# Prologue rework of the fused attention and quantised FFN kernel: weight quantisation shared between two engines, input loads reordered, and the Vector engine's set-up interleaved with the first pipeline steps

A Trainium2 kernel in raw Bass, reviewed for correctness before it was run.

## The reference

~~~python
import numpy as np
import jax
import jax.numpy as jnp
def _softmax(x, axis=-1):
    return jax.nn.softmax(x, axis=axis)
def _gelu(x):
    return jax.nn.gelu(x, approximate=True)
def _silu(x):
    return jax.nn.silu(x)
def _sigmoid(x):
    return jax.nn.sigmoid(x)
def _layernorm(x, axis=-1, eps=1e-05):
    m = jnp.mean(x, axis=axis, keepdims=True)
    v = jnp.var(x, axis=axis, keepdims=True)
    return (x - m) / jnp.sqrt(v + eps)
def _scatter_add(tgt, idx, src, axis=0):
    return tgt.at[idx].add(src)
def _segment_sum(src, seg, n):
    return jax.ops.segment_sum(src, seg, n)
kernel_name = 'mk_xattn_ffn_d1_seqx_r2_3bedf5'
def setup_inputs(seed: int=0):
    np.random.seed(seed)
    _w = jnp.asarray
    def _rec_inputs():
        import jax
        import jax.numpy as jnp
        _rk = jax.random.key(seed)
        x = -0.0005207 + 1.001 * jax.random.normal(jax.random.fold_in(_rk, 1), (4, 2048, 512), jnp.float32)
        _lenS = 2048 - jax.random.randint(jax.random.fold_in(_rk, 7), (4,), 0, max(1, 2048 // 4) + 1, jnp.int32)
        _lenS2 = 154 - jax.random.randint(jax.random.fold_in(_rk, 8), (4,), 0, max(1, 154 // 4) + 1, jnp.int32)
        _ctx_1024P = jax.random.normal(jax.random.fold_in(_rk, 11), (4, 16, 512), jnp.float32)
        _ctx_1024c = jax.random.dirichlet(jax.random.fold_in(_rk, 511), 0.3 * jnp.ones((16,), jnp.float32), (4, 154))
        _ctx_1024t = jnp.einsum('bsk,bkd->bsd', _ctx_1024c, _ctx_1024P)
        _ctx_1024t = _ctx_1024t * jax.lax.rsqrt(jnp.mean(jnp.square(_ctx_1024t)) + 1e-12) * 0.953939
        ctx_1024 = -5.72187e-05 + 0.999849 * (_ctx_1024t + 0.3 * jax.random.normal(jax.random.fold_in(_rk, 611), (4, 154, 512), jnp.float32))
        return (x, ctx_1024)
    x, ctx_1024 = _rec_inputs()
    def _L0_xattn_setup():
        import jax, jax.numpy as jnp
        import numpy as np
        key = jax.random.key(seed)
        ks = jax.random.split(key, 5)
        b, n_q, n_kv = (16, 128, 2048)
        query_dim, context_dim, heads, dim_head = (512, 512, 16, 64)
        inner = heads * dim_head
        x = jax.random.normal(ks[0], (b, n_q, query_dim), dtype=jnp.float32)
        context = jax.random.normal(ks[1], (b, n_kv, context_dim), dtype=jnp.float32)
        Wq = jax.random.normal(ks[2], (query_dim, inner), dtype=jnp.float32) * query_dim ** (-0.5)
        Wkv = jax.random.normal(ks[3], (context_dim, 2 * inner), dtype=jnp.float32) * context_dim ** (-0.5)
        Wout = jax.random.normal(ks[4], (inner, query_dim), dtype=jnp.float32) * inner ** (-0.5)
        bout = jnp.zeros((query_dim,), dtype=jnp.float32)
        return {'x': x, 'context': context, 'Wq': Wq, 'Wkv': Wkv, 'Wout': Wout, 'bout': bout}
    _L0_xattn_all = _L0_xattn_setup()
    _L0_xattn_in = {k: v for k, v in _L0_xattn_all.items() if k in ('Wq', 'Wkv', 'Wout', 'bout')}
    del _L0_xattn_all
    def _L0_ffn_setup():
        import jax, jax.numpy as jnp
        import numpy as np
        EPS = 1e-05
        def act_quant(x):
            scale = 127.0 / jnp.clip(jnp.max(jnp.abs(x), axis=-1, keepdims=True), EPS, None)
            xq = jnp.clip(jnp.round(x * scale), -128.0, 127.0)
            return (xq, scale)
        def weight_quant(w):
            scale = 1.0 / jnp.clip(jnp.mean(jnp.abs(w)), EPS, None)
            wq = jnp.clip(jnp.round(w * scale), -1.0, 1.0)
            return (wq, scale)
        def qlinear(x, w, b):
            xq, sx = act_quant(x)
            wq, sw = weight_quant(w)
            y = jnp.einsum('bsd,hd->bsh', xq, wq) / (sx * sw)
            return y + b
        def layernorm(x, gamma, beta):
            mu = jnp.mean(x, axis=-1, keepdims=True)
            var = jnp.mean(jnp.square(x - mu), axis=-1, keepdims=True)
            return (x - mu) * jax.lax.rsqrt(var + EPS) * gamma + beta
        key = jax.random.key(seed)
        ks = jax.random.split(key, 6)
        dim, hidden = (512, 2048)
        B, S = (4, 1024)
        x = jax.random.normal(ks[0], (B, S, dim), dtype=jnp.float32)
        w1 = jax.random.normal(ks[1], (hidden, dim), dtype=jnp.float32) * (1.0 / np.sqrt(dim))
        b1 = jnp.zeros((hidden,), dtype=jnp.float32)
        w2 = jax.random.normal(ks[2], (dim, hidden), dtype=jnp.float32) * (1.0 / np.sqrt(hidden))
        b2 = jnp.zeros((dim,), dtype=jnp.float32)
        gamma = jnp.ones((dim,), dtype=jnp.float32)
        beta = jnp.zeros((dim,), dtype=jnp.float32)
        return {'x': x, 'w1': w1, 'b1': b1, 'w2': w2, 'b2': b2, 'gamma': gamma, 'beta': beta}
    _L0_ffn_all = _L0_ffn_setup()
    _L0_ffn_in = {k: v for k, v in _L0_ffn_all.items() if k in ('w1', 'b1', 'w2', 'b2', 'gamma', 'beta')}
    del _L0_ffn_all
    return {'x': x, 'ctx_1024': ctx_1024, 'L0_xattn_Wq': _L0_xattn_in['Wq'], 'L0_xattn_Wkv': _L0_xattn_in['Wkv'], 'L0_xattn_Wout': _L0_xattn_in['Wout'], 'L0_xattn_bout': _L0_xattn_in['bout'], 'L0_ffn_w1': _L0_ffn_in['w1'], 'L0_ffn_b1': _L0_ffn_in['b1'], 'L0_ffn_w2': _L0_ffn_in['w2'], 'L0_ffn_b2': _L0_ffn_in['b2'], 'L0_ffn_gamma': _L0_ffn_in['gamma'], 'L0_ffn_beta': _L0_ffn_in['beta']}
def reference(x, ctx_1024, L0_xattn_Wq, L0_xattn_Wkv, L0_xattn_Wout, L0_xattn_bout, L0_ffn_w1, L0_ffn_b1, L0_ffn_w2, L0_ffn_b2, L0_ffn_gamma, L0_ffn_beta):
    import jax
    import jax.numpy as jnp
    def _L0_xattn_ref(x, context, Wq, Wkv, Wout, bout):
        import jax, jax.numpy as jnp
        import numpy as np
        heads, dim_head = (16, 64)
        b, n_q, _ = x.shape
        n_kv = context.shape[1]
        scale = dim_head ** (-0.5)
        q = x @ Wq
        kv = context @ Wkv
        k, v = jnp.split(kv, 2, axis=-1)
        def split_heads(t):
            bb, n, _ = t.shape
            return t.reshape(bb, n, heads, dim_head).transpose(0, 2, 1, 3)
        q, k, v = map(split_heads, (q, k, v))
        i_idx = jnp.arange(n_q)[:, None]
        j_idx = jnp.arange(n_kv)[None, :]
        mask = j_idx % n_q == i_idx
        sim = jnp.einsum('bhid,bhjd->bhij', q, k) * scale
        max_neg = -jnp.finfo(sim.dtype).max
        sim = jnp.where(mask[None, None, :, :], sim, max_neg)
        attn = jax.nn.softmax(sim, axis=-1)
        out = jnp.einsum('bhij,bhjd->bhid', attn, v)
        out = out.transpose(0, 2, 1, 3).reshape(b, n_q, heads * dim_head)
        return out @ Wout + bout
    def _L0_ffn_ref(x, w1, b1, w2, b2, gamma, beta):
        import jax, jax.numpy as jnp
        import numpy as np
        EPS = 1e-05
        def act_quant(x):
            scale = 127.0 / jnp.clip(jnp.max(jnp.abs(x), axis=-1, keepdims=True), EPS, None)
            xq = jnp.clip(jnp.round(x * scale), -128.0, 127.0)
            return (xq, scale)
        def weight_quant(w):
            scale = 1.0 / jnp.clip(jnp.mean(jnp.abs(w)), EPS, None)
            wq = jnp.clip(jnp.round(w * scale), -1.0, 1.0)
            return (wq, scale)
        def qlinear(x, w, b):
            xq, sx = act_quant(x)
            wq, sw = weight_quant(w)
            y = jnp.einsum('bsd,hd->bsh', xq, wq) / (sx * sw)
            return y + b
        def layernorm(x, gamma, beta):
            mu = jnp.mean(x, axis=-1, keepdims=True)
            var = jnp.mean(jnp.square(x - mu), axis=-1, keepdims=True)
            return (x - mu) * jax.lax.rsqrt(var + EPS) * gamma + beta
        h = layernorm(x, gamma, beta)
        h = qlinear(h, w1, b1)
        h = jax.nn.gelu(h, approximate=False)
        out = qlinear(h, w2, b2)
        return out
    x = x + _L0_xattn_ref(_layernorm(x, axis=-1), ctx_1024, L0_xattn_Wq, L0_xattn_Wkv, L0_xattn_Wout, L0_xattn_bout)
    x = x + _L0_ffn_ref(_layernorm(x, axis=-1), L0_ffn_w1, L0_ffn_b1, L0_ffn_w2, L0_ffn_b2, L0_ffn_gamma, L0_ffn_beta)
    return x
_drawn_inputs = setup_inputs
def setup_inputs(seed=0):
    import zlib
    import numpy as np
    out = dict(_drawn_inputs(seed))
    spreads = {'L0_xattn_bout': (0.0, 0.1),
     'L0_ffn_b1': (0.0, 0.1),
     'L0_ffn_b2': (0.0, 0.1),
     'L0_ffn_gamma': (1.0, 0.2),
     'L0_ffn_beta': (0.0, 0.307)}
    factors = {}
    for name, (base, spread) in spreads.items():
        noise = np.random.default_rng([zlib.crc32(name.encode()), seed]).standard_normal(out[name].shape)
        drawn = base * np.exp(spread * noise) if base else spread * noise
        out[name] = jnp.asarray(drawn.astype(out[name].dtype))
    for name, factor in factors.items():
        out[name] = (out[name] * factor).astype(out[name].dtype)
    return out
~~~

## The kernel before

This version passed the check below.

~~~python
import concourse.bass as bass
from concourse import mybir
from contextlib import ExitStack
FP32 = mybir.dt.float32
BF16 = mybir.dt.bfloat16
I16 = mybir.dt.int16
ALU = mybir.AluOpType
ACT = mybir.ActivationFunctionType
AX = mybir.AxisListType
P = 128
B, S, D = 4, 2048, 512
HID = 2048
KV = 154
INNER = 1024
T = B * S // P
KD, KH, KI = D // P, HID // P, INNER // P
HALF = HID // 2
BODY = 8
TURNS = T // BODY
TAIL = KV - P
NB = B * (TAIL + 1)
WELEMS = HID * D
EPS = 1e-5
QMAX = 127.0
OFFSET = 2 ** 14
ROUND = 1.5 * 2 ** 23
MAGIC = ROUND + OFFSET
def block_program(nc, x, ctxT, wvT, wout, bout, w1T, b1, w2T, b2, gamma, beta, out, tail_rows):
    es = ExitStack()
    with es:
        def sb(name, shape, dt=FP32):
            return es.enter_context(nc.sbuf_tensor(name, shape, dt))
        def ps(name, shape, dt=FP32):
            return es.enter_context(nc.psum_tensor(name, shape, dt))
        def sem(name):
            return es.enter_context(nc.semaphore(name))
        w1q = sb("w1q", [P, KD, HID], BF16)
        w2q = sb("w2q", [P, KH, D], BF16)
        gamma_b = sb("gamma_b", [P, D])
        beta_b = sb("beta_b", [P, D])
        b2_b = sb("b2_b", [P, D])
        bout_b = sb("bout_b", [P, D])
        b1_b = sb("b1_b", [P, HID])
        attn = sb("attn", [P, 4 * B, D])
        ident = sb("ident", [P, P], BF16)
        x1 = sb("x1", [P, 8, D])
        xb = sb("xb", [P, 8, D])
        hx = sb("hx", [P, 4, D])
        xqT = sb("xqT", [P, 2, KD, P], BF16)
        hid = sb("hid", [P, 2, HID])
        hround = sb("hround", [P, 2, HID])
        hqT = sb("hqT", [P, 2, KH, P], BF16)
        y = sb("y", [P, 4, D])
        stat6 = sb("stat6", [P, 8, 6])
        mv = sb("mv", [P, 8, 2])
        var_e = sb("var_e", [P, 8])
        rstd = sb("rstd", [P, 8])
        xmax = sb("xmax", [P, 8])
        xstep = sb("xstep", [P, 8])
        xscale = sb("xscale", [P, 8])
        xdeq = sb("xdeq", [P, 8])
        hmax = sb("hmax", [P, 8])
        hstep = sb("hstep", [P, 8])
        hscale = sb("hscale", [P, 8])
        hdeq = sb("hdeq", [P, 8])
        neg_half = sb("neg_half", [P, 1])
        flat = xb[:, :, :].rearrange("p r n -> p (r n)")
        ctx = flat[:, 0:KD * B * KV].rearrange("p (k n) -> p k n", k=KD)
        ctx_tail = flat[:, KD * B * KV:KD * (B * KV + NB)]\
            .rearrange("p (k n) -> p k n", k=KD)
        raw = sb("raw", [P, 2 * KI, D])
        wv_raw, wout_raw = raw[:, 0:KI, :], raw[:, KI:2 * KI, :]
        w2_raw = raw[:, :, :].rearrange("p k n -> p (k n)")
        w1_raw = [hid, hround]
        wvo = hqT[:, :, :, :].rearrange("p a k n -> p (a k n)").bitcast(FP32)\
            .rearrange("p (k n) -> p k n", k=KD)
        tail_out = y[0:NB, 0, :]
        wpart = sb("wpart", [P, 2, 16])
        wsum = sb("wsum", [P, 2])
        wmean = sb("wmean", [P, 2])
        wscale = sb("wscale", [P, 2])
        ones = sb("ones", [P, P])
        p_ffn1 = ps("p_ffn1", [P, HID])
        p_hT = ps("p_hT", [P, KH, P], BF16)
        p_xT = ps("p_xT", [P, KD, 2 * P], BF16)
        p_y = ps("p_y", [P, D])
        p_wsum = p_hT[:, :, :].rearrange("p k n -> p (k n)").bitcast(FP32)
        ins_loaded = [sem(f"ins_loaded{i}") for i in range(KI)]
        ctx_loaded = sem("ctx_loaded")
        w1_loaded = [sem(f"w1_loaded{k}") for k in range(2)]
        w2_loaded = [sem(f"w2_loaded{k}") for k in range(4)]
        vec_loaded = sem("vec_loaded")
        b1_loaded = sem("b1_loaded")
        ones_set, ident_set = sem("ones_set"), sem("ident_set")
        wvo_done, wvo_copied = sem("wvo_done"), sem("wvo_copied")
        ctx_means, tail_gathered = sem("ctx_means"), sem("tail_gathered")
        attn_done, attn_copied = sem("attn_done"), sem("attn_copied")
        tail_stored = sem("tail_stored")
        attn_spread = [sem(f"attn_spread{b}") for b in range(B)]
        wparts_done = [sem(f"wparts_done{j}") for j in range(2)]
        wsum_done = [sem(f"wsum_done{j}") for j in range(2)]
        wtotal_done = [sem(f"wtotal_done{j}") for j in range(2)]
        wmean_done = [sem(f"wmean_done{j}") for j in range(2)]
        wscale_done = [sem(f"wscale_done{j}") for j in range(2)]
        wround_done = [sem(f"wround_done{j}") for j in range(2)]
        wclip_done = [sem(f"wclip_done{j}") for j in range(2)]
        wq_ready = [sem(f"wq_ready{j}") for j in range(2)]
        x_loaded = [sem(f"x_loaded{r}") for r in range(8)]
        x1_ready, xb_ready = sem("x1_ready"), sem("xb_ready")
        bn_done, stats_ready = sem("bn_done"), sem("stats_ready")
        var_e_done, rstd_ready = sem("var_e_done"), sem("rstd_ready")
        xstd_done, xgamma_done, xnormed = sem("xstd_done"), sem("xgamma_done"), sem("xnormed")
        xmax_done, xstep_done, xscale_ready = sem("xmax_done"), sem("xstep_done"), sem("xscale_ready")
        xdeq_ready, xround_done = sem("xdeq_ready"), sem("xround_done")
        xT_done, xqT_ready = sem("xT_done"), sem("xqT_ready")
        ffn1_done, bias_done, gelu_done = sem("ffn1_done"), sem("bias_done"), sem("gelu_done")
        hmax_done, hstep_done, hscale_ready = sem("hmax_done"), sem("hstep_done"), sem("hscale_ready")
        hdeq_ready, hround_done = sem("hdeq_ready"), sem("hround_done")
        hT_done, hqT_ready = sem("hT_done"), sem("hqT_ready")
        ffn2_done, y_ready = sem("ffn2_done"), sem("y_ready")
        y_stored = [sem(f"y_stored{r}") for r in range(4)]
        def col(t, c):
            return t[:, c % 8:c % 8 + 1]
        def live(i, c, ahead):
            return not isinstance(i, int) or 0 <= BODY * i + c + ahead < T
        def run(eng, step):
            for c in range(BODY - 6, BODY):
                step(-1, c)
            for c in range(BODY):
                step(0, c)
            with eng.Fori(1, TURNS - 1) as i:
                for c in range(BODY):
                    step(i, c)
            for c in range(BODY):
                step(TURNS - 1, c)
            for c in range(3):
                step(TURNS, c)
        block = es.enter_context(nc.Block())
        @block.sync
        def _(sp):
            for k in range(KI):
                sp.dma_start(wv_raw[:, k, :], wvT[k * P:(k + 1) * P, :]).then_inc(ins_loaded[k], 16)
            sp.dma_start(bout_b[:, :], bout.partition_broadcast(P)).then_inc(vec_loaded, 16)
            for k in range(2):
                for h in range(2):
                    sp.dma_start(w1_raw[k][:, h, :], w1T[(2 * k + h) * P:(2 * k + h + 1) * P, :])\
                        .then_inc(w1_loaded[k], 16)
            for v, t in ((gamma_b, gamma), (beta_b, beta), (b2_b, b2)):
                sp.dma_start(v[:, :], t.partition_broadcast(P)).then_inc(vec_loaded, 16)
            for t in range(2):
                sp.dma_start(x1[:, t, :], x[t * P:(t + 1) * P, :]).then_inc(x_loaded[t], 16)
            sp.dma_start(b1_b[:, :], b1.partition_broadcast(P)).then_inc(b1_loaded, 16)
            sp.wait_ge(wvo_done, 4)
            for k in range(4):
                sp.dma_start(raw[:, 4 * k:4 * k + 4, :],
                             w2T[k * 4 * P:(k + 1) * 4 * P, :].rearrange("(k p) n -> p k n", p=P))\
                    .then_inc(w2_loaded[k], 16)
            sp.wait_ge(attn_copied, 1)
            sp.dma_start(tail_rows, tail_out).then_inc(tail_stored, 16)
            sp.wait_ge(tail_stored, 16)
            for b in range(B):
                mean = tail_rows[B * TAIL + b, :]
                sp.dma_start(attn[0:TAIL, 4 * b + 1, :], tail_rows[b * TAIL:(b + 1) * TAIL, :])\
                    .then_inc(attn_spread[b], 16)
                sp.dma_start(attn[TAIL:P, 4 * b + 1, :], mean.partition_broadcast(P - TAIL))\
                    .then_inc(attn_spread[b], 16)
                for r in (2, 3):
                    sp.dma_start(attn[:, 4 * b + r, :], mean.partition_broadcast(P))\
                        .then_inc(attn_spread[b], 16)
            def step(i, c):
                s = BODY * i + c
                if live(i, c, 8):
                    if live(i, c, 0):
                        sp.wait_ge(xb_ready, s + 1)
                    sp.dma_start(x1[:, c, :], x[bass.ds((s + 8) * P, P), :]).then_inc(x_loaded[c], 16)
                if live(i, c, -3):
                    sp.wait_ge(y_ready, s - 2)
                    sp.dma_start(out[bass.ds((s - 3) * P, P), :], y[:, (c - 3) % 4, :])\
                        .then_inc(y_stored[(c - 3) % 4], 16)
            run(sp, step)
            for r in range(4):
                sp.wait_ge(y_stored[r], 16 * (T // 4))
        @block.gpsimd
        def _(pool):
            pool.memset(ones[:, :], 1.0).then_inc(ones_set, 1)
            pool.memset(neg_half[:, :], -0.5).then_inc(ones_set, 1)
            pool.memset(ident[:, :], 0.0).then_inc(ident_set, 1)
            pool.wait_ge(ident_set, 1)
            pool.affine_select(out=ident[:, :], in_=ident[:, :], compare_op=ALU.not_equal, fill=1.0,
                               base=0, pattern=[[-1, P]], channel_multiplier=1).then_inc(ident_set, 1)
            pool.wait_ge(ones_set, 2)
            pool.wait_ge(attn_copied, 2)
            pool.wait_ge(attn_spread[0], 64)
            def step(i, c):
                s = BODY * i + c
                if live(i, c, 1):
                    pool.wait_ge(xscale_ready, s + 2)
                    if not live(i, c, 0):
                        pool.wait_ge(wmean_done[0], 1)
                    pool.tensor_tensor(col(xdeq, c + 1), col(xstep, c + 1), wmean[:, 0:1], ALU.mult)\
                        .then_inc(xdeq_ready, 1)
                    h = hx[:, (c + 1) % 4, :]
                    pool.tensor_scalar(h, h, col(xscale, c + 1), MAGIC, ALU.mult, ALU.add)\
                        .then_inc(xround_done, 1)
                n, r = i + (c + 6) // BODY, (c + 6) % BODY
                if live(i, c, -2):
                    pool.wait_ge(hstep_done, s - 1)
                    if not live(i, c, -3):
                        pool.wait_ge(wmean_done[1], 1)
                if live(i, c, 6):
                    pool.wait_ge(x_loaded[r], 16 * (n + 1))
                if live(i, c, 4):
                    pool.wait_ge(stats_ready, s + 5)
                if live(i, c, -2):
                    pool.tensor_tensor(col(hdeq, c - 2), col(hstep, c - 2), wmean[:, 1:2], ALU.mult)\
                        .then_inc(hdeq_ready, 1)
                if live(i, c, 6):
                    at = 2 * n + r if r < 2 else 4 * (n // 2) + 2
                    if isinstance(i, int):
                        a = attn[:, at, :]
                    else:
                        a = attn[:, bass.ds(at, 1), :].rearrange("p a n -> p (a n)")
                    pool.tensor_tensor(x1[:, r, :], x1[:, r, :], a, ALU.add).then_inc(x1_ready, 1)
                if live(i, c, 4):
                    pool.tensor_scalar(col(var_e, c + 4), mv[:, (c + 4) % 8, 1:2], 1.0 + EPS, EPS * EPS,
                                       ALU.mult, ALU.add).then_inc(var_e_done, 1)
                    pool.wait_ge(var_e_done, s + 5)
                    pool.tensor_tensor(col(rstd, c + 4), col(var_e, c + 4), neg_half[:, :], ALU.pow)\
                        .then_inc(rstd_ready, 1)
                if live(i, c, 2):
                    if not live(i, c, 1):
                        pool.wait_ge(vec_loaded, 64)
                        pool.wait_ge(attn_copied, 1 + B)
                        for b in range(1, B):
                            pool.wait_ge(attn_spread[b], 64)
                    pool.wait_ge(xstd_done, s + 3)
                    if live(i, c, -6):
                        pool.wait_ge(y_ready, s - 5)
                    pool.tensor_tensor(xb[:, (c + 2) % 8, :], x1[:, (c + 2) % 8, :], b2_b[:, :], ALU.add)\
                        .then_inc(xb_ready, 1)
                if live(i, c, 3):
                    h = hx[:, (c + 3) % 4, :]
                    pool.wait_ge(xstd_done, s + 4)
                    if not live(i, c, 2):
                        pool.wait_ge(vec_loaded, 64)
                    pool.tensor_tensor(h, h, gamma_b[:, :], ALU.mult).then_inc(xgamma_done, 1)
                    pool.wait_ge(xgamma_done, s + 4)
                    pool.tensor_tensor(h, h, beta_b[:, :], ALU.add).then_inc(xnormed, 1)
            run(pool, step)
        @block.scalar
        def _(act):
            for k in range(KI):
                act.dma_start(wout_raw[:, k, :], wout[k * P:(k + 1) * P, :]).then_inc(ins_loaded[k], 16)
            act.dma_start(ctx[:, :, :], ctxT.rearrange("(k p) n -> p k n", p=P)).then_inc(ctx_loaded, 16)
            for m in range(KD):
                act.wait_ge(wvo_done, m + 1)
                nc.scalar.activation(wvo[:, m, :], p_ffn1[:, m * D:(m + 1) * D], ACT.Copy)\
                    .then_inc(wvo_copied, 1)
            def quantise(j, pieces, targets):
                act.wait_ge(wscale_done[j], 1)
                for n, w in enumerate(pieces):
                    nc.scalar.activation(w, w, ACT.Copy, scale=wscale[:, j:j + 1], bias=ROUND)\
                        .then_inc(wround_done[j], 1)
                for n, (w, q) in enumerate(zip(pieces, targets)):
                    act.wait_ge(wclip_done[j], n + 1)
                    nc.scalar.activation(q, w, ACT.Copy, bias=-ROUND).then_inc(wq_ready[j], 1)
            quantise(0, [w1_raw[k // 2][:, k % 2, :] for k in range(KD)], [w1q[:, k, :] for k in range(KD)])
            for n in range(16):
                if n % 4 == 0:
                    act.wait_ge(w2_loaded[n // 4], 16)
                if n >= 1:
                    act.wait_ge(wparts_done[1], n)
                nc.scalar.activation(y[:, 2, :], raw[:, n, :], ACT.Abs, accum_out=wpart[:, 1, n:n + 1])\
                    .then_inc(wparts_done[1], 1)
            quantise(1, [w2_raw[:, k * HID:(k + 1) * HID] for k in range(4)],
                     [w2q[:, 4 * k:4 * k + 4, :].rearrange("p k n -> p (k n)") for k in range(4)])
            def step(i, c):
                s = BODY * i + c
                if live(i, c, -2):
                    for h in range(2):
                        act.wait_ge(hT_done, 2 * (s - 2) + h + 1)
                        if h == 0 and live(i, c, -4):
                            act.wait_ge(ffn2_done, s - 3)
                        nc.scalar.activation(hqT[:, c % 2, 8 * h:8 * h + 8, :],
                                             p_hT[:, 8 * h:8 * h + 8, :].bitcast(I16),
                                             ACT.Copy, bias=-float(OFFSET)).then_inc(hqT_ready, 1)
                if live(i, c, -1):
                    act.wait_ge(hscale_ready, s)
                    if live(i, c, -3):
                        act.wait_ge(hT_done, 2 * (s - 2))
                    nc.scalar.activation(hround[:, (c - 1) % 2, :], hid[:, (c - 1) % 2, :], ACT.Copy,
                                         scale=col(hscale, c - 1), bias=MAGIC).then_inc(hround_done, 1)
                if live(i, c, 0):
                    act.wait_ge(bias_done, 2 * s + 1)
                    g = hid[:, c % 2, 0:HALF]
                    nc.scalar.activation(g, g, ACT.Gelu).then_inc(gelu_done, 1)
                if live(i, c, 1):
                    act.wait_ge(xT_done, s + 2)
                    if live(i, c, -1):
                        act.wait_ge(ffn1_done, 2 * s)
                    nc.scalar.activation(xqT[:, (c + 1) % 2, :, :], p_xT[:, :, 0:P].bitcast(I16),
                                         ACT.Copy, bias=-float(OFFSET)).then_inc(xqT_ready, 1)
                if live(i, c, 0):
                    act.wait_ge(bias_done, 2 * s + 2)
                    g = hid[:, c % 2, HALF:HID]
                    nc.scalar.activation(g, g, ACT.Gelu).then_inc(gelu_done, 1)
            run(act, step)
        @block.vector
        def _(dve):
            dve.wait_ge(ctx_loaded, 16)
            for b in range(B):
                nc.vector.tensor_reduce(ctx_tail[:, :, B * TAIL + b], ctx[:, :, b * KV:(b + 1) * KV], AX.X, ALU.add)\
                    .then_inc(ctx_means, 1)
                nc.vector.tensor_copy(ctx_tail[:, :, b * TAIL:(b + 1) * TAIL],
                                      ctx[:, :, b * KV + P:(b + 1) * KV]).then_inc(tail_gathered, 1)
            dve.wait_ge(ctx_means, B)
            nc.vector.tensor_scalar(ctx_tail[:, :, B * TAIL:NB], ctx_tail[:, :, B * TAIL:NB],
                                    1.0 / KV, None, ALU.mult).then_inc(tail_gathered, 1)
            def total(j):
                dve.wait_ge(wparts_done[j], 16)
                nc.vector.tensor_reduce(wsum[:, j:j + 1], wpart[:, j, :], AX.X, ALU.add).then_inc(wsum_done[j], 1)
            def mean(j):
                dve.wait_ge(wtotal_done[j], 1)
                nc.vector.tensor_scalar(wmean[:, j:j + 1], p_wsum[:, j * D:j * D + 1], 1.0 / WELEMS, EPS,
                                        ALU.mult, ALU.max).then_inc(wmean_done[j], 1)
                dve.wait_ge(wmean_done[j], 1)
                nc.vector.reciprocal(wscale[:, j:j + 1], wmean[:, j:j + 1]).then_inc(wscale_done[j], 1)
            def clip(j, pieces):
                for n, w in enumerate(pieces):
                    dve.wait_ge(wround_done[j], n + 1)
                    nc.vector.tensor_scalar(w, w, ROUND - 1.0, ROUND + 1.0, ALU.max, ALU.min)\
                        .then_inc(wclip_done[j], 1)
            for k in range(2):
                dve.wait_ge(w1_loaded[k], 32)
                nc.vector.tensor_reduce(wpart[:, 0, 8 * k:8 * k + 8],
                                        w1_raw[k][:, :, :].rearrange("p h (a n) -> p (h a) n", n=D),
                                        AX.X, ALU.add, apply_absolute_value=True).then_inc(wparts_done[0], 8)
            total(0)
            mean(0)
            clip(0, [w1_raw[k // 2][:, k % 2, :] for k in range(KD)])
            dve.wait_ge(vec_loaded, 16)
            dve.wait_ge(attn_done, 1)
            nc.vector.tensor_tensor(tail_out, p_y[0:NB, :], bout_b[0:NB, :], ALU.add).then_inc(attn_copied, 1)
            for b in range(B):
                dve.wait_ge(attn_done, b + 2)
                nc.vector.tensor_tensor(attn[:, 4 * b, :], p_ffn1[:, b * D:(b + 1) * D], bout_b[:, :], ALU.add)\
                    .then_inc(attn_copied, 1)
            total(1)
            mean(1)
            clip(1, [w2_raw[:, k * HID:(k + 1) * HID] for k in range(4)])
            dve.wait_ge(vec_loaded, 64)
            dve.wait_ge(b1_loaded, 16)
            def bias(i, c, s, h):
                dve.wait_ge(ffn1_done, 2 * s + h + 1)
                nc.vector.scalar_tensor_tensor(hid[:, c % 2, h * HALF:(h + 1) * HALF],
                                               p_ffn1[:, h * HALF:(h + 1) * HALF], col(xdeq, c),
                                               b1_b[:, h * HALF:(h + 1) * HALF], ALU.mult, ALU.add)\
                    .then_inc(bias_done, 1)
            def step(i, c):
                s = BODY * i + c
                if live(i, c, 3):
                    dve.wait_ge(rstd_ready, s + 4)
                    if live(i, c, -1):
                        dve.wait_ge(xT_done, s)
                    nc.vector.tensor_scalar(hx[:, (c + 3) % 4, :], x1[:, (c + 3) % 8, :],
                                            mv[:, (c + 3) % 8, 0:1], col(rstd, c + 3),
                                            ALU.subtract, ALU.mult).then_inc(xstd_done, 1)
                if live(i, c, -1):
                    dve.wait_ge(gelu_done, 2 * s)
                    nc.vector.tensor_reduce(col(hmax, c - 1), hid[:, (c - 1) % 2, :], AX.X, ALU.max,
                                            apply_absolute_value=True).then_inc(hmax_done, 1)
                if live(i, c, -3):
                    dve.wait_ge(ffn2_done, s - 2)
                    dve.wait_ge(hdeq_ready, s - 2)
                    dve.wait_ge(xb_ready, s - 2)
                    if live(i, c, -7):
                        dve.wait_ge(y_stored[(c - 3) % 4], 16 * (2 * i + (c - 3) // 4))
                    nc.vector.scalar_tensor_tensor(y[:, (c - 3) % 4, :], p_y[:, :], col(hdeq, c - 3),
                                                   xb[:, (c - 3) % 8, :], ALU.mult, ALU.add)\
                        .then_inc(y_ready, 1)
                if live(i, c, -1):
                    dve.wait_ge(hmax_done, s)
                    nc.vector.tensor_scalar(col(hstep, c - 1), col(hmax, c - 1), EPS, 1.0 / QMAX,
                                            ALU.max, ALU.mult).then_inc(hstep_done, 1)
                    dve.wait_ge(hstep_done, s)
                    nc.vector.reciprocal(col(hscale, c - 1), col(hstep, c - 1)).then_inc(hscale_ready, 1)
                if live(i, c, 0):
                    dve.wait_ge(xdeq_ready, s + 1)
                    if live(i, c, -2):
                        dve.wait_ge(hround_done, s - 1)
                    bias(i, c, s, 0)
                if live(i, c, 2):
                    dve.wait_ge(xnormed, s + 3)
                    nc.vector.tensor_reduce(col(xmax, c + 2), hx[:, (c + 2) % 4, :], AX.X, ALU.max,
                                            apply_absolute_value=True).then_inc(xmax_done, 1)
                if live(i, c, 5):
                    dve.wait_ge(x1_ready, s + 6)
                    nc.vector.bn_stats(stat6[:, (c + 5) % 8, :], x1[:, (c + 5) % 8, :]).then_inc(bn_done, 1)
                if live(i, c, 2):
                    dve.wait_ge(xmax_done, s + 3)
                    nc.vector.tensor_scalar(col(xstep, c + 2), col(xmax, c + 2), EPS, 1.0 / QMAX,
                                            ALU.max, ALU.mult).then_inc(xstep_done, 1)
                if live(i, c, 0):
                    bias(i, c, s, 1)
                if live(i, c, 2):
                    dve.wait_ge(xstep_done, s + 3)
                    if live(i, c, 5):
                        dve.wait_ge(bn_done, s + 6)
                    nc.vector.reciprocal(col(xscale, c + 2), col(xstep, c + 2)).then_inc(xscale_ready, 1)
                if live(i, c, 5):
                    if not live(i, c, 2):
                        dve.wait_ge(bn_done, s + 6)
                    nc.vector.bn_aggr(mv[:, (c + 5) % 8, :], stat6[:, (c + 5) % 8, :]).then_inc(stats_ready, 1)
            run(dve, step)
        @block.tensor
        def _(pe):
            for k in range(KI):
                pe.wait_ge(ins_loaded[k], 32)
                for m in range(KD):
                    mm = nc.tensor.matmul(p_ffn1[:, m * D:(m + 1) * D], wv_raw[:, k, m * P:(m + 1) * P],
                                          wout_raw[:, k, :], start=(k == 0), stop=(k == KI - 1))
                    if k == KI - 1:
                        mm.then_inc(wvo_done, 1)
            pe.wait_ge(ones_set, 1)
            pe.wait_ge(wsum_done[0], 1)
            nc.tensor.matmul(p_wsum[:, 0:1], ones[:, :], wsum[:, 0:1], start=True, stop=True)\
                .then_inc(wtotal_done[0], 1)
            pe.wait_ge(tail_gathered, B + 1)
            for k in range(KD):
                pe.wait_ge(wvo_copied, k + 1)
                mm = nc.tensor.matmul(p_y[0:NB, :], ctx_tail[:, k, :], wvo[:, k, :],
                                      start=(k == 0), stop=(k == KD - 1))
            mm.then_inc(attn_done, 1)
            for b in range(B):
                for k in range(KD):
                    mm = nc.tensor.matmul(p_ffn1[:, b * D:(b + 1) * D], ctx[:, k, b * KV:b * KV + P],
                                          wvo[:, k, :], start=(k == 0), stop=(k == KD - 1))
                mm.then_inc(attn_done, 1)
            pe.wait_ge(wsum_done[1], 1)
            nc.tensor.matmul(p_wsum[:, D:D + 1], ones[:, :], wsum[:, 1:2], start=True, stop=True)\
                .then_inc(wtotal_done[1], 1)
            pe.wait_ge(ident_set, 2)
            def step(i, c):
                s = BODY * i + c
                if live(i, c, -2):
                    pe.wait_ge(hround_done, s - 1)
                    if not live(i, c, -3):
                        pe.wait_ge(wmean_done[1], 1)
                    else:
                        pe.wait_ge(hqT_ready, 2 * (s - 2))
                    low = hround[:, c % 2, :].bitcast(BF16).rearrange("p (n two) -> p n two", two=2)[:, :, 0]
                    for k in range(KH):
                        tr = nc.tensor.transpose(p_hT[:, k, :], low[:, k * P:(k + 1) * P], ident[:, :])
                        if k % 8 == 7:
                            tr.then_inc(hT_done, 1)
                if live(i, c, 0):
                    if not live(i, c, -1):
                        pe.wait_ge(wq_ready[0], KD)
                        pe.wait_ge(attn_copied, 1 + B)
                    pe.wait_ge(xqT_ready, s + 1)
                    for n in range(4):
                        if n % 2 == 0 and live(i, c, -1):
                            pe.wait_ge(bias_done, 2 * (s - 1) + n // 2 + 1)
                        for k in range(KD):
                            mm = nc.tensor.matmul(p_ffn1[:, n * D:(n + 1) * D], xqT[:, c % 2, k, :],
                                                  w1q[:, k, n * D:(n + 1) * D], start=(k == 0), stop=(k == KD - 1))
                        if n % 2 == 1:
                            mm.then_inc(ffn1_done, 1)
                if live(i, c, 1):
                    pe.wait_ge(xround_done, s + 2)
                    if live(i, c, 0):
                        pe.wait_ge(xqT_ready, s + 1)
                    low = hx[:, (c + 1) % 4, :].bitcast(BF16).rearrange("p (n two) -> p n two", two=2)[:, :, 0]
                    for k in range(KD):
                        tr = nc.tensor.transpose(p_xT[:, k, 0:P], low[:, k * P:(k + 1) * P], ident[:, :])
                    tr.then_inc(xT_done, 1)
                if live(i, c, -2):
                    if not live(i, c, -3):
                        pe.wait_ge(wq_ready[1], 4)
                    else:
                        pe.wait_ge(y_ready, s - 2)
                    for k in range(KH):
                        if k % 8 == 0:
                            pe.wait_ge(hqT_ready, 2 * (s - 2) + k // 8 + 1)
                        mm = nc.tensor.matmul(p_y[:, :], hqT[:, c % 2, k, :], w2q[:, k, :],
                                              start=(k == 0), stop=(k == KH - 1))
                    mm.then_inc(ffn2_done, 1)
            run(pe, step)
def kernel(x, ctx_1024, L0_xattn_Wq, L0_xattn_Wkv, L0_xattn_Wout, L0_xattn_bout,
           L0_ffn_w1, L0_ffn_b1, L0_ffn_w2, L0_ffn_b2, L0_ffn_gamma, L0_ffn_beta):
    import numpy as np
    import concourse.bacc as bacc
    from concourse.bass_utils import run_bass_kernel_spmd
    f = np.ascontiguousarray
    ctx = np.asarray(ctx_1024)
    arrays = {
        "x": f(np.asarray(x).reshape(B * S, D)),
        "ctxT": f(ctx.reshape(B * KV, D).T),
        "wvT": f(np.asarray(L0_xattn_Wkv)[:, INNER:].T),
        "wout": f(np.asarray(L0_xattn_Wout)),
        "bout": f(np.asarray(L0_xattn_bout)),
        "w1T": f(np.asarray(L0_ffn_w1).T),
        "b1": f(np.asarray(L0_ffn_b1)),
        "w2T": f(np.asarray(L0_ffn_w2).T),
        "b2": f(np.asarray(L0_ffn_b2)),
        "gamma": f(np.asarray(L0_ffn_gamma)),
        "beta": f(np.asarray(L0_ffn_beta)),
    }
    nc = bacc.Bacc("TRN2", target_bir_lowering=False, num_devices=1)
    args = {n: nc.dram_tensor(n, a.shape, mybir.dt.from_np(a.dtype), kind="ExternalInput").ap()
            for n, a in arrays.items()}
    out = nc.dram_tensor("out", (B * S, D), FP32, kind="ExternalOutput").ap()
    tail_rows = nc.dram_tensor("tail_rows", (NB, D), FP32, kind="Internal").ap()
    block_program(nc, out=out, tail_rows=tail_rows, **args)
    r = run_bass_kernel_spmd(nc, [arrays], core_ids=[0])
    return np.asarray(r.results[0]["out"]).reshape(B, S, D)
~~~

## The change

The change shortens the time before the steady pipeline starts. Rounding and storing of the ternary weights is split, with Scalar handling pieces 0 and 1 and Vector rounding and storing pieces 2 and 3. The loads of `x`, `w2`, `b2` and `b1` are issued in the order in which they are needed, and the late attention rows and `w2` scale work are slotted between the Vector engine's prologue steps. In the steady loop, the output combination is placed ahead of the `hmax` reduction so that Vector does not wait on Gelu first.

~~~diff
--- before.py
+++ after.py
@@ -103,8 +103,10 @@
         wmean_done = [sem(f"wmean_done{j}") for j in range(2)]
         wscale_done = [sem(f"wscale_done{j}") for j in range(2)]
         wround_done = [sem(f"wround_done{j}") for j in range(2)]
         wclip_done = [sem(f"wclip_done{j}") for j in range(2)]
+        wround_dve = [sem(f"wround_dve{j}") for j in range(2)]
+        wclip_dve = [sem(f"wclip_dve{j}") for j in range(2)]
         wq_ready = [sem(f"wq_ready{j}") for j in range(2)]
         x_loaded = [sem(f"x_loaded{r}") for r in range(8)]
         x1_ready, xb_ready = sem("x1_ready"), sem("xb_ready")
         bn_done, stats_ready = sem("bn_done"), sem("stats_ready")
@@ -122,10 +124,12 @@
         def col(t, c):
             return t[:, c % 8:c % 8 + 1]
         def live(i, c, ahead):
             return not isinstance(i, int) or 0 <= BODY * i + c + ahead < T
-        def run(eng, step):
+        def run(eng, step, before=None):
             for c in range(BODY - 6, BODY):
+                if before and c - BODY in before:
+                    before[c - BODY]()
                 step(-1, c)
             for c in range(BODY):
                 step(0, c)
             with eng.Fori(1, TURNS - 1) as i:
@@ -134,45 +138,60 @@
             for c in range(BODY):
                 step(TURNS - 1, c)
             for c in range(3):
                 step(TURNS, c)
+        def w_piece(j, n):
+            return w1_raw[n // 2][:, n % 2, :] if j == 0 else w2_raw[:, n * HID:(n + 1) * HID]
+        def wq_piece(j, n):
+            return w1q[:, n, :] if j == 0 else w2q[:, 4 * n:4 * n + 4, :].rearrange("p k n -> p (k n)")
         block = es.enter_context(nc.Block())
         @block.sync
         def _(sp):
+            def load_x(t):
+                sp.dma_start(x1[:, t, :], x[t * P:(t + 1) * P, :]).then_inc(x_loaded[t], 16)
             for k in range(KI):
                 sp.dma_start(wv_raw[:, k, :], wvT[k * P:(k + 1) * P, :]).then_inc(ins_loaded[k], 16)
             sp.dma_start(bout_b[:, :], bout.partition_broadcast(P)).then_inc(vec_loaded, 16)
             for k in range(2):
                 for h in range(2):
                     sp.dma_start(w1_raw[k][:, h, :], w1T[(2 * k + h) * P:(2 * k + h + 1) * P, :])\
                         .then_inc(w1_loaded[k], 16)
-            for v, t in ((gamma_b, gamma), (beta_b, beta), (b2_b, b2)):
+            for v, t in ((gamma_b, gamma), (beta_b, beta)):
                 sp.dma_start(v[:, :], t.partition_broadcast(P)).then_inc(vec_loaded, 16)
-            for t in range(2):
-                sp.dma_start(x1[:, t, :], x[t * P:(t + 1) * P, :]).then_inc(x_loaded[t], 16)
-            sp.dma_start(b1_b[:, :], b1.partition_broadcast(P)).then_inc(b1_loaded, 16)
-            sp.wait_ge(wvo_done, 4)
-            for k in range(4):
+            for t in range(6):
+                load_x(t)
+            def load_w2(k):
                 sp.dma_start(raw[:, 4 * k:4 * k + 4, :],
                              w2T[k * 4 * P:(k + 1) * 4 * P, :].rearrange("(k p) n -> p k n", p=P))\
                     .then_inc(w2_loaded[k], 16)
-            sp.wait_ge(attn_copied, 1)
-            sp.dma_start(tail_rows, tail_out).then_inc(tail_stored, 16)
-            sp.wait_ge(tail_stored, 16)
-            for b in range(B):
+            def spread_tail(b):
                 mean = tail_rows[B * TAIL + b, :]
                 sp.dma_start(attn[0:TAIL, 4 * b + 1, :], tail_rows[b * TAIL:(b + 1) * TAIL, :])\
                     .then_inc(attn_spread[b], 16)
                 sp.dma_start(attn[TAIL:P, 4 * b + 1, :], mean.partition_broadcast(P - TAIL))\
                     .then_inc(attn_spread[b], 16)
                 for r in (2, 3):
                     sp.dma_start(attn[:, 4 * b + r, :], mean.partition_broadcast(P))\
                         .then_inc(attn_spread[b], 16)
+            sp.wait_ge(wvo_done, 4)
+            load_w2(0)
+            load_w2(1)
+            sp.wait_ge(attn_copied, 1)
+            sp.dma_start(tail_rows, tail_out).then_inc(tail_stored, 16)
+            load_w2(2)
+            sp.wait_ge(tail_stored, 16)
+            spread_tail(0)
+            load_w2(3)
+            sp.dma_start(b2_b[:, :], b2.partition_broadcast(P)).then_inc(vec_loaded, 16)
+            load_x(6)
+            load_x(7)
+            sp.dma_start(b1_b[:, :], b1.partition_broadcast(P)).then_inc(b1_loaded, 16)
+            for b in range(1, B):
+                spread_tail(b)
             def step(i, c):
                 s = BODY * i + c
-                if live(i, c, 8):
-                    if live(i, c, 0):
-                        sp.wait_ge(xb_ready, s + 1)
+                if live(i, c, 8) and live(i, c, 0):
+                    sp.wait_ge(xb_ready, s + 1)
                     sp.dma_start(x1[:, c, :], x[bass.ds((s + 8) * P, P), :]).then_inc(x_loaded[c], 16)
                 if live(i, c, -3):
                     sp.wait_ge(y_ready, s - 2)
                     sp.dma_start(out[bass.ds((s - 3) * P, P), :], y[:, (c - 3) % 4, :])\
@@ -255,26 +274,27 @@
             for m in range(KD):
                 act.wait_ge(wvo_done, m + 1)
                 nc.scalar.activation(wvo[:, m, :], p_ffn1[:, m * D:(m + 1) * D], ACT.Copy)\
                     .then_inc(wvo_copied, 1)
-            def quantise(j, pieces, targets):
+            def quantise(j):
                 act.wait_ge(wscale_done[j], 1)
-                for n, w in enumerate(pieces):
+                for n in range(2):
+                    w = w_piece(j, n)
                     nc.scalar.activation(w, w, ACT.Copy, scale=wscale[:, j:j + 1], bias=ROUND)\
                         .then_inc(wround_done[j], 1)
-                for n, (w, q) in enumerate(zip(pieces, targets)):
+                for n in range(2):
                     act.wait_ge(wclip_done[j], n + 1)
-                    nc.scalar.activation(q, w, ACT.Copy, bias=-ROUND).then_inc(wq_ready[j], 1)
-            quantise(0, [w1_raw[k // 2][:, k % 2, :] for k in range(KD)], [w1q[:, k, :] for k in range(KD)])
-            for n in range(16):
-                if n % 4 == 0:
-                    act.wait_ge(w2_loaded[n // 4], 16)
+                    nc.scalar.activation(wq_piece(j, n), w_piece(j, n), ACT.Copy, bias=-ROUND)\
+                        .then_inc(wq_ready[j], 1)
+            quantise(0)
+            for n in range(8):
+                if n % 2 == 0:
+                    act.wait_ge(w2_loaded[n // 2], 16)
                 if n >= 1:
                     act.wait_ge(wparts_done[1], n)
-                nc.scalar.activation(y[:, 2, :], raw[:, n, :], ACT.Abs, accum_out=wpart[:, 1, n:n + 1])\
-                    .then_inc(wparts_done[1], 1)
-            quantise(1, [w2_raw[:, k * HID:(k + 1) * HID] for k in range(4)],
-                     [w2q[:, 4 * k:4 * k + 4, :].rearrange("p k n -> p (k n)") for k in range(4)])
+                nc.scalar.activation(y[:, 2:4, :], raw[:, 2 * n:2 * n + 2, :], ACT.Abs,
+                                     accum_out=wpart[:, 1, n:n + 1]).then_inc(wparts_done[1], 1)
+            quantise(1)
             def step(i, c):
                 s = BODY * i + c
                 if live(i, c, -2):
                     for h in range(2):
@@ -315,42 +335,69 @@
                                       ctx[:, :, b * KV + P:(b + 1) * KV]).then_inc(tail_gathered, 1)
             dve.wait_ge(ctx_means, B)
             nc.vector.tensor_scalar(ctx_tail[:, :, B * TAIL:NB], ctx_tail[:, :, B * TAIL:NB],
                                     1.0 / KV, None, ALU.mult).then_inc(tail_gathered, 1)
-            def total(j):
-                dve.wait_ge(wparts_done[j], 16)
-                nc.vector.tensor_reduce(wsum[:, j:j + 1], wpart[:, j, :], AX.X, ALU.add).then_inc(wsum_done[j], 1)
-            def mean(j):
+            def mean(j, parts):
+                dve.wait_ge(wparts_done[j], parts)
+                nc.vector.tensor_reduce(wsum[:, j:j + 1], wpart[:, j, 0:parts], AX.X, ALU.add)\
+                    .then_inc(wsum_done[j], 1)
                 dve.wait_ge(wtotal_done[j], 1)
                 nc.vector.tensor_scalar(wmean[:, j:j + 1], p_wsum[:, j * D:j * D + 1], 1.0 / WELEMS, EPS,
                                         ALU.mult, ALU.max).then_inc(wmean_done[j], 1)
                 dve.wait_ge(wmean_done[j], 1)
                 nc.vector.reciprocal(wscale[:, j:j + 1], wmean[:, j:j + 1]).then_inc(wscale_done[j], 1)
-            def clip(j, pieces):
-                for n, w in enumerate(pieces):
+            def round_weights(j):
+                dve.wait_ge(wscale_done[j], 1)
+                for n in (2, 3):
+                    w = w_piece(j, n)
+                    nc.vector.tensor_scalar(w, w, wscale[:, j:j + 1], ROUND, ALU.mult, ALU.add)\
+                        .then_inc(wround_dve[j], 1)
+            def clip(j, n):
+                if n < 2:
                     dve.wait_ge(wround_done[j], n + 1)
-                    nc.vector.tensor_scalar(w, w, ROUND - 1.0, ROUND + 1.0, ALU.max, ALU.min)\
-                        .then_inc(wclip_done[j], 1)
+                else:
+                    dve.wait_ge(wround_dve[j], n - 1)
+                w = w_piece(j, n)
+                nc.vector.tensor_scalar(w, w, ROUND - 1.0, ROUND + 1.0, ALU.max, ALU.min)\
+                    .then_inc(wclip_done[j] if n < 2 else wclip_dve[j], 1)
+            def put_out(j, n):
+                dve.wait_ge(wclip_dve[j], n - 1)
+                nc.vector.tensor_scalar(wq_piece(j, n), w_piece(j, n), -ROUND, None, ALU.add)\
+                    .then_inc(wq_ready[j], 1)
             for k in range(2):
                 dve.wait_ge(w1_loaded[k], 32)
                 nc.vector.tensor_reduce(wpart[:, 0, 8 * k:8 * k + 8],
                                         w1_raw[k][:, :, :].rearrange("p h (a n) -> p (h a) n", n=D),
                                         AX.X, ALU.add, apply_absolute_value=True).then_inc(wparts_done[0], 8)
-            total(0)
-            mean(0)
-            clip(0, [w1_raw[k // 2][:, k % 2, :] for k in range(KD)])
+            mean(0, 16)
+            round_weights(0)
+            clip(0, 0)
             dve.wait_ge(vec_loaded, 16)
             dve.wait_ge(attn_done, 1)
             nc.vector.tensor_tensor(tail_out, p_y[0:NB, :], bout_b[0:NB, :], ALU.add).then_inc(attn_copied, 1)
-            for b in range(B):
+            def attn_rows(b):
                 dve.wait_ge(attn_done, b + 2)
                 nc.vector.tensor_tensor(attn[:, 4 * b, :], p_ffn1[:, b * D:(b + 1) * D], bout_b[:, :], ALU.add)\
                     .then_inc(attn_copied, 1)
-            total(1)
-            mean(1)
-            clip(1, [w2_raw[:, k * HID:(k + 1) * HID] for k in range(4)])
-            dve.wait_ge(vec_loaded, 64)
-            dve.wait_ge(b1_loaded, 16)
+            clip(0, 1)
+            clip(0, 2)
+            attn_rows(0)
+            clip(0, 3)
+            put_out(0, 2)
+            put_out(0, 3)
+            attn_rows(1)
+            def finish_w2():
+                for n in range(2):
+                    clip(1, n)
+                for n in (2, 3):
+                    clip(1, n)
+                for n in (2, 3):
+                    put_out(1, n)
+                dve.wait_ge(b1_loaded, 16)
+            before = {-4: lambda: attn_rows(2),
+                      -3: lambda: attn_rows(3),
+                      -2: lambda: mean(1, 8),
+                      -1: lambda: round_weights(1)}
             def bias(i, c, s, h):
                 dve.wait_ge(ffn1_done, 2 * s + h + 1)
                 nc.vector.scalar_tensor_tensor(hid[:, c % 2, h * HALF:(h + 1) * HALF],
                                                p_ffn1[:, h * HALF:(h + 1) * HALF], col(xdeq, c),
@@ -364,12 +411,8 @@
                         dve.wait_ge(xT_done, s)
                     nc.vector.tensor_scalar(hx[:, (c + 3) % 4, :], x1[:, (c + 3) % 8, :],
                                             mv[:, (c + 3) % 8, 0:1], col(rstd, c + 3),
                                             ALU.subtract, ALU.mult).then_inc(xstd_done, 1)
-                if live(i, c, -1):
-                    dve.wait_ge(gelu_done, 2 * s)
-                    nc.vector.tensor_reduce(col(hmax, c - 1), hid[:, (c - 1) % 2, :], AX.X, ALU.max,
-                                            apply_absolute_value=True).then_inc(hmax_done, 1)
                 if live(i, c, -3):
                     dve.wait_ge(ffn2_done, s - 2)
                     dve.wait_ge(hdeq_ready, s - 2)
                     dve.wait_ge(xb_ready, s - 2)
@@ -378,14 +421,20 @@
                     nc.vector.scalar_tensor_tensor(y[:, (c - 3) % 4, :], p_y[:, :], col(hdeq, c - 3),
                                                    xb[:, (c - 3) % 8, :], ALU.mult, ALU.add)\
                         .then_inc(y_ready, 1)
                 if live(i, c, -1):
+                    dve.wait_ge(gelu_done, 2 * s)
+                    nc.vector.tensor_reduce(col(hmax, c - 1), hid[:, (c - 1) % 2, :], AX.X, ALU.max,
+                                            apply_absolute_value=True).then_inc(hmax_done, 1)
+                if live(i, c, -1):
                     dve.wait_ge(hmax_done, s)
                     nc.vector.tensor_scalar(col(hstep, c - 1), col(hmax, c - 1), EPS, 1.0 / QMAX,
                                             ALU.max, ALU.mult).then_inc(hstep_done, 1)
                     dve.wait_ge(hstep_done, s)
                     nc.vector.reciprocal(col(hscale, c - 1), col(hstep, c - 1)).then_inc(hscale_ready, 1)
                 if live(i, c, 0):
+                    if not live(i, c, -1):
+                        finish_w2()
                     dve.wait_ge(xdeq_ready, s + 1)
                     if live(i, c, -2):
                         dve.wait_ge(hround_done, s - 1)
                     bias(i, c, s, 0)
@@ -410,9 +459,9 @@
                 if live(i, c, 5):
                     if not live(i, c, 2):
                         dve.wait_ge(bn_done, s + 6)
                     nc.vector.bn_aggr(mv[:, (c + 5) % 8, :], stat6[:, (c + 5) % 8, :]).then_inc(stats_ready, 1)
-            run(dve, step)
+            run(dve, step, before)
         @block.tensor
         def _(pe):
             for k in range(KI):
                 pe.wait_ge(ins_loaded[k], 32)
~~~

## The check

The check is the build for the chip, then a run in the instruction-level simulator with its race detector on. The run must end, and the outputs must be finite and agree with the reference within bounds. The ways it can end:

A. it passes
B. a data race: two accesses to the same memory (SBUF, PSUM or DRAM) that nothing orders, a PSUM bank conflict among them
C. a semaphore race: a wait that different increments can meet, or an increment or clear that is not ordered with a wait and can change what the wait sees
D. deadlock or hang: instructions wait on each other for ever, whether the build finds the cycle, the simulator stops, or the run times out
E. NaN or inf turns up in an output or on the way
F. wrong values: finite, but they differ from the reference by more than the check allows
G. a read of memory that was never written or still holds another tile's data, or an access out of bounds
H. the build refuses the kernel: no space, an operand or instruction that the hardware rules do not allow, or a check of the builder such as low-precision accumulation
I. the chip stops the program with an error

## The review, before the run

**Deadlock in the new prologue order (highest risk).** PE blocks on `pe.wait_ge(wsum_done[1], 1)` before any step. That increment now comes from `mean(1, 8)`, which Vector runs before its step s=-2.
- Vector's earlier steps, s=-6 to -3, wait on other engines only through `x1_ready` and `rstd_ready`, both from Pool.
- Pool's s=-6 to -3 needs `attn_copied` 2, `attn_spread[0]`, `stats_ready`, `xstd_done` and `vec_loaded` 64. The b2 load behind that 64 needs only `attn_copied` 1 and `tail_stored`.
- `attn_copied` 5 is first needed by Pool at s=-2. Vector has run `attn_rows(3)` before its own s=-3, and PE produces `attn_done` 5 before it blocks.
- `wparts_done[1]` 8 needs Scalar past `quantise(0)`, which needs `clip(0, 1)` in Vector's preamble, and needs `load_w2(3)`, which needs only the tail store.

Scalar then sits in `quantise(1)` until `finish_w2` at Vector s=0. Up to that point Vector waits for `rstd_ready` 4, `xnormed` 2 and `x1_ready` 5. All come from Pool steps up to s=-1, and those need nothing from Scalar's steps. After `clip(1, 1)`, Scalar goes on to s=-1 and PE's s=0 gets `xqT_ready` 1. No cycle remains.

**Semaphore counts.**
- `wround_done` and `wclip_done`: 2 each, with waits `n + 1` up to 2.
- `wround_dve` and `wclip_dve`: 2 each, with waits `n - 1` of 1 and 2.
- `wq_ready`: 2 from Scalar plus 2 from Vector. PE waits for `KD` = 4 and for 4, so only the full total satisfies it.
- `wparts_done[1]`: 8, waited as 8. `wpart[:, j, 0:parts]` reads only the 8 written columns.
- `vec_loaded`: still 64. Vector dropped its wait for 64, but it reads only `bout_b` (wait 16, as before) and `b1_b` (`b1_loaded`).
- `x_loaded`: tiles 0 to 7 load once up front. The step reloads only where `live(i, c, 8) and live(i, c, 0)`, after `xb_ready`.

**Aliased buffers.**
- `hid` and `hround` hold w1. Scalar's and Vector's last reads increment `wq_ready[0]`. PE waits for 4 before `ffn1_done`, which gates the first `hid` write and, through `bias_done`, Scalar's `hround` write.
- `raw`: w2 loads follow `wvo_done` 4. The in-place rounding follows `wparts_done[1]` 8, so all Abs reads are over.
- `y[:, 2:4, :]` as Abs scratch is disjoint from `tail_out` in `y[:, 0]`. Vector has waited for all 8 parts before any `y` tile is written.
- `xb` over `ctx`: Pool's first write still waits for `attn_copied` 1+B.
- `x1` is not aliased, so early loads are safe.

**PSUM.** PE's step 0 waits for `attn_copied` 5 before reusing `p_ffn1`. `p_wsum` in `p_hT` is protected by `wmean_done[1]` at s=2. `p_y` is covered by the same `attn_copied` wait.

**Steady loop.** The y tile for s-3 needs PE, Scalar and Pool work through step s-1, not this step's `hmax`. `p_y`, `xb` and `y` keep their own waits, so moving `hmax` later removes no ordering.

**Numerics.** Vector's multiply then add of ROUND gives the nearest integer; clipping at ROUND±1 and adding -ROUND yields exactly -1, 0 or 1 in bf16. In-place operands coincide exactly, so a two-port mode is harmless.

**Run helper.** `c - BODY` covers -6 to -1 and the keys are -4 to -1. `finish_w2` is emitted only at s=0, because `live` is always true for a loop register.

**Least trusted place.** The Abs activation now has a `[P, 2, 512]` input with a `[P, 1]` `accum_out`. The sum must cover both free dimensions; the Trainium skill's page "ScalarE activation tables" says the accumulator adds results along the free dim. If only one row were summed, the w2 scale would be wrong, and a shape check could also refuse it. The operand is contiguous, and full accumulation is the natural behaviour.

Chances: A 86%, B 4%, C 2%, D 3%, E 0.5%, F 2%, G 0.5%, H 1.5%, I 0.5%.

Forecast: A

## The result

The version passed the check.

## Which parts matter

Each of these was run through the same check:

- the change without its part at lines 158 to 276 (from `sp.wait_ge(attn_copied, 1)`) of the kernel before: failed with a data race ("RaceCondition: Single-core race (core 0) / READ(hround) without proper synchronization with prior op WRITE(hround) which is DVE instruction #15, but this READ is only synchronized with DVE instructions through #14. / Prior Instruction I-1409 : DVE TensorScalarPtr wait:S[wscale_done0]>=1 out=[dt.float32@hround_set:[[4096, 128], [1, 2048]]] in=[dt.float32@hround_set:[[4096, 128], [1, 2048]], dt.float32@wscale_set:[[2, 128], [1, 1]], 12582912] op0=AluOpType.mult reverse0=False op1=AluOpType.add reverse1=False apply_transpose=False is_tensor_scalar_addr=Fals")

## Why

**The split of the weight pieces.** This is the one place that a run with a part left out bears on. The change gives Scalar `for n in range(2)` in `quantise` and gives Vector `for n in (2, 3)` in `round_weights` and in the later `put_out` calls. For w1, `w_piece` maps pieces 0 and 1 to `hid` and pieces 2 and 3 to `hround`. During rounding the two engines therefore work on different memory.

The run without the part from line 158 to 276 puts back the old Scalar `quantise`, which rounds all four pieces, while Vector still rounds 2 and 3. It failed with a race on `hround`. The prior write is a Vector multiply by `wscale` and add of 12582912, which is ROUND. Its wait is `wscale_done0`.

Counting Vector's instructions gives eight for the context sums and copies, one scaling, two w1 reductions and three in `mean`. The reciprocal is therefore #14 and the first `round_weights` piece is #15. A reader synchronised only through #14 fits Scalar's old rounding of piece 2, which waits only on `act.wait_ge(wscale_done[j], 1)`. The report does not print the reader, so that is an inference. It explains why both halves of the split must change together.

**Separate semaphores for the split.** Vector's pieces use `wround_dve` and `wclip_dve`. Had Vector also incremented `wround_done`, its own increments could have met the `n + 1` wait in `clip` before Scalar had rounded piece 0 (not run). `wq_ready[j]` is shared by both engines, and it is safe because PE waits only for the full total of 4.

**Scalar held in its prologue.** On Vector, `finish_w2()` stands in step s=0 before `bias(i, c, s, 0)`. On Scalar, `quantise(1)` stands before all steps and waits for `wclip_done[1]` to reach 2. Vector's `bias` waits for `ffn1_done`. PE produces that after `xqT_ready`, which Scalar gives in step s=-1, after `quantise(1)`.

If `finish_w2()` stood after that `bias` call, Vector would wait on PE, PE on Scalar, and Scalar on Vector's later clips (not run). As written, the clips come first. What Vector's steps need from Pool before them (`rstd_ready` 4, and `xnormed` and `x1_ready` from earlier steps) comes from Pool steps that do not depend on Scalar's steps.

**Late attention rows.** `attn_rows(2)` and `attn_rows(3)` now run before Vector's steps s=-4 and s=-3. They read `p_ffn1`, and PE reuses it only after `pe.wait_ge(attn_copied, 1 + B)`. Pool first needs `attn_copied` 5 at s=-2, and only after that wait gives `xnormed` 2, which Vector's s=-1 waits for. Hooking `attn_rows(3)` after Vector's s=-1 work would therefore close a cycle (not run).

**The w2 scale.** Scalar's eight Abs instructions each cover two rows of `raw`, and Vector sums `wpart[:, j, 0:parts]` with `parts` 8. Summing all 16 columns would have read 8 that were never written (not run). The pass shows that `accum_out` over a two-row operand gave an acceptable scale in the simulator.

**The steady loop.** The `y` combination for tile s-3 waits on `ffn2_done`, `hdeq_ready` and `xb_ready`. All are produced from work up to step s-1, so moving it ahead of the `hmax` reduction creates no dependency on the current step.

**Not settled.** The failing mix also put back the end of the sync block, and the race is all its report shows. By the diff, the mix then defines `load_w2` without calling it and has no `b2` load, so it could not have ended correctly even without the race. The load order, the hooks in `run` and the reordered `y` step were never removed one at a time, so their safety rests on the passing run and the code.

## On a chip

The simulator pass does not show how many bytes have landed at a partial DMA count. `dve.wait_ge(vec_loaded, 16)`, which stood in the kernel before as well, is meant for the `bout` load while other loads increment the same semaphore, and the Trainium skill's page "DMA: Bandwidth & Descriptors" says such a wait can pass before the first transfer has landed. By that page's account of strongly ordered increments, Vector's earlier full `w1_loaded` waits probably cover it, provided those later loads use all 16 engines; no run on a chip is shown.

## The review in hindsight

The forecast was right. The deciding step was tracing Scalar's hold in `quantise(1)` up to Vector's s=0 and concluding "After `clip(1, 1)`, Scalar goes on to s=-1 and PE's s=0 gets `xqT_ready` 1. No cycle remains." The code bears that out.

There is one real gap. The run with a part left out raced on `hround`, by the inference above because Scalar and Vector rounded the same w1 piece, and the review never states that the two engines' pieces are disjoint. Its entry on `hid` and `hround` covers only the hand-over from the weights to the pipeline. `w_piece` with `range(2)` against `(2, 3)` would have closed the point in one line.

The place it trusted least, the two-row `accum_out`, held in the simulator. Its remark on `vec_loaded`, "wait 16, as before", leans on the earlier pass rather than on an argument about loads in flight on one semaphore.

## What to carry to other kernels

When work on one buffer is split between two engines, write down which engine owns which piece and check that both loops were changed to match. The run with Scalar's half of the split put back raced on `hround`; by the reading above, both engines waited only for the same scale and then touched the same piece. Where transfers in flight share a semaphore, wait for the full total, or show what else proves that the needed one has landed.
